# A change to a kernel

A Trainium2 kernel in Tile for eight cores. Each change is traced through the code before it is run; then its result is given, and at the end why.

## The inputs

From the reference program:

~~~python
kernel_name = 'mk_flamingo_gated_d1_seqx_r4_421739'
~~~

The reference program's inputs, by name, type and shape, before any split over the cores:

~~~text
x: bfloat16 [2, 1024, 256]
ctx_1024: bfloat16 [2, 77, 256]
fside_BxS2_0: bfloat16 [2, 77]
g_xattn: bfloat16 [1]
g_ffn: bfloat16 [1]
L0_xattn_Wq: bfloat16 [256, 1024]
L0_xattn_Wk: bfloat16 [256, 1024]
L0_xattn_Wv: bfloat16 [256, 1024]
L0_xattn_Wo: bfloat16 [1024, 256]
L0_ffn_wr: bfloat16 [256, 8]
L0_ffn_br: bfloat16 [8]
L0_ffn_w1: bfloat16 [8, 256, 1024]
L0_ffn_b1: bfloat16 [8, 1024]
L0_ffn_w2: bfloat16 [8, 1024, 256]
L0_ffn_b2: bfloat16 [8, 256]
~~~

## The kernel

This version passes the check below.

~~~python
import concourse.bass as bass
from concourse import mybir
from concourse.libnrt import CoreAddress, get_dma_mask_from_physical
from concourse.masks import make_identity
from concourse.replica_groups import logical_to_physical_core_id
F32 = mybir.dt.float32
BF = mybir.dt.bfloat16
I32 = mybir.dt.int32
F16 = mybir.dt.float16
U32 = mybir.dt.uint32
ALU = mybir.AluOpType
ACT = mybir.ActivationFunctionType
AX = mybir.AxisListType
EPS = 1e-5
def input_shard_spec():
    return {
        "x": ("core_a", ("core_b", "hbm"), None),
        "ctx_1024": ("core_a", None, None),
        "fside_BxS2_0": ("core_a", None),
    }
def kernel(tc, ins, outs):
    nc = tc.nc
    x = ins["x"][0]
    ctx = ins["ctx_1024"][0]
    S = 77
    with tc.sbuf_pool(name="sb", bufs=1) as sb, tc.psum_pool(name="ps", bufs=8) as ps, tc.manual_schedule():
        uid = [0]
        def T(shape, dt, name):
            return sb.tile(shape, dt, name=name)
        zz = T([128, 256], BF, "zz")
        def PB(dt=F32, warm=0):
            uid[0] += 1
            p = ps.tile([128, 512 if dt == F32 else 1024], dt, name=f"ps{uid[0]}", tag="ps")
            o = p[:].bitcast(F32) if dt == BF else p[:]
            for _ in range(warm):
                nc.tensor.matmul(o[:, 0:256], lhsT=zz[:, 0:128], rhs=zz[:], start=True, stop=True)
            return p
        def fill(n):
            PB(F32, n)
        xb = T([128, 2, 256], BF, "xb")
        cb = T([S, 256], BF, "cb")
        Wq = T([128, 2, 1024], BF, "Wq")
        Wk = T([128, 2, 1024], BF, "Wk")
        Wv = T([128, 2, 1024], BF, "Wv")
        Wo = T([128, 8, 256], BF, "Wo")
        W1 = T([128, 8, 2, 1024], BF, "W1")
        W2 = [T([128, 8, 4, 256], BF, f"W2{h}") for h in range(2)]
        ind = T([S, 1], BF, "ind")
        wr = T([128, 2, 8], BF, "wr")
        br = T([128, 8], BF, "br")
        b1 = T([8, 1024], BF, "b1")
        b2 = T([8, 256], BF, "b2")
        gx = T([128, 2], BF, "gx")
        xv = x.rearrange("(t p) f -> p t f", p=128)
        nc.sync.dma_start(out=xb[:, 0], in_=xv[:, 0])
        nc.scalar.dma_start(out=xb[:, 1], in_=xv[:, 1])
        nc.sync.dma_start(out=cb[:], in_=ctx)
        wkv = ins["L0_xattn_Wk"].rearrange("(k p) f -> p k f", p=128)
        wqv = ins["L0_xattn_Wq"].rearrange("(k p) f -> p k f", p=128)
        for a in range(2):
            nc.sync.dma_start(out=Wk[:, :, a * 512:a * 512 + 512], in_=wkv[:, :, a * 512:a * 512 + 512])
            (nc.sync if a else nc.scalar).dma_start(out=Wq[:, :, a * 512:a * 512 + 512], in_=wqv[:, :, a * 512:a * 512 + 512])
        nc.sync.dma_start(out=Wv[:], in_=ins["L0_xattn_Wv"].rearrange("(k p) f -> p k f", p=128))
        nc.scalar.preload_act_table(ACT.Exp)
        nc.sync.dma_start(out=ind[:], in_=ins["fside_BxS2_0"][0].rearrange("(p o) -> p o", o=1))
        nc.sync.dma_start(out=wr[:], in_=ins["L0_ffn_wr"].rearrange("(k p) e -> p k e", p=128))
        nc.sync.dma_start(out=br[:], in_=ins["L0_ffn_br"][None, :].to_broadcast([128, 8]))
        nc.sync.dma_start(out=gx[:, 0:1], in_=ins["g_xattn"][None, :].to_broadcast([128, 1]))
        nc.sync.dma_start(out=gx[:, 1:2], in_=ins["g_ffn"][None, :].to_broadcast([128, 1]))
        nc.sync.dma_start(out=Wo[:], in_=ins["L0_xattn_Wo"].rearrange("(j p) f -> p j f", p=128))
        nc.sync.dma_start(out=b1[:], in_=ins["L0_ffn_b1"][:, :])
        nc.sync.dma_start(out=b2[:], in_=ins["L0_ffn_b2"][:, :])
        for e in range(8):
            nc.sync.dma_start(out=W1[:, e], in_=ins["L0_ffn_w1"][e].rearrange("(k p) f -> p k f", p=128))
        for h in range(2):
            for e in range(8):
                nc.sync.dma_start(out=W2[h][:, e], in_=ins["L0_ffn_w2"][e, h * 512:(h + 1) * 512, :].rearrange("(k p) h -> p k h", p=128))
        nc.vector.memset(zz[:], 0.0)
        ident = T([128, 128], BF, "ident")
        make_identity(nc, ident[:])
        mhalf = T([128, 2], F32, "mhalf")
        nc.vector.memset(mhalf[:], -0.5)
        nmx = [T([128, 128], BF, f"nmx{i}") for i in range(2)]
        for t in nmx:
            nc.vector.memset(t[:], 0.0)
        vb = [T([S, 8, 65], BF, f"vb{n}") for n in range(2)]
        for t in vb:
            nc.vector.memset(t[:, :, 64:65], 1.0)
        ones = T([128, 128], BF, "ones")
        nc.vector.memset(ones[:], 1.0)
        sel = T([128, 8, S], BF, "sel")
        nc.vector.memset(sel[:], 0.0)
        E8 = T([8, 512], BF, "E8")
        nc.vector.memset(E8[:], 0.0)
        mv1 = [T([128, 2], F32, f"mv1{i}") for i in range(2)]
        st1 = [T([128, 6], F32, f"st1{i}") for i in range(2)]
        rs1 = [T([128, 1], F32, f"rs1{i}") for i in range(2)]
        ve1 = [T([128, 1], F32, f"ve1{i}") for i in range(2)]
        for i in range(2):
            nc.vector.bn_stats(out=st1[i][:], in_=xb[:, i])
            nc.vector.bn_aggr(out=mv1[i][:], in_=st1[i][:])
            nc.vector.tensor_scalar(out=ve1[i][:], in0=mv1[i][:, 1:2], scalar1=EPS, scalar2=None, op0=ALU.add)
            nc.gpsimd.tensor_tensor(out=rs1[i][:], in0=ve1[i][:], in1=mhalf[:, 0:1], op=ALU.pow)
        for s in range(2):
            v = sel[64 * s:64 * s + 64]
            nc.gpsimd.affine_select(out=v, in_=v, pattern=[[-1, 8], [0, S]], compare_op=ALU.not_equal, fill=1.0, base=0, channel_multiplier=1)
        triU = T([128, 128], BF, "triU")
        nc.gpsimd.memset(triU[:], 1.0)
        nc.gpsimd.affine_select(out=triU[:], in_=triU[:], pattern=[[1, 128]], compare_op=ALU.is_gt, fill=0.0, base=0, channel_multiplier=-1)
        iota = T([128, 8, 64], F16, "iota")
        nc.gpsimd.iota(iota[:], [[256, 8], [1, 64]], base=0, channel_multiplier=0, allow_small_or_imprecise_dtypes=True)
        iota8 = T([128, 8], F32, "iota8")
        nc.gpsimd.iota(iota8[:], [[1, 8]], base=0, channel_multiplier=0, allow_small_or_imprecise_dtypes=True)
        base = T([128, 2, 8], BF, "base")
        nc.gpsimd.iota(base[:], [[0, 2], [2, 8]], base=0, channel_multiplier=0, allow_small_or_imprecise_dtypes=True)
        e8v = E8[:].rearrange("p (e c) -> p e c", e=8)
        nc.gpsimd.affine_select(out=e8v, in_=e8v, pattern=[[-1, 8], [0, 64]], compare_op=ALU.not_equal, fill=1.0, base=0, channel_multiplier=1)
        iotaO = T([128, 2, 64], F16, "iotaO")
        nc.gpsimd.iota(iotaO[:], [[0, 2], [1, 64]], base=64, channel_multiplier=0, allow_small_or_imprecise_dtypes=True)
        pieces = [(i, h) for i in range(2) for h in range(2)]
        every = [T([64, 7, 256], BF, f"every{i}{h}") for i, h in pieces]
        identf = T([128, 128], F32, "identf")
        wrf = T([128, 2, 8], F32, "wrf")
        nc.gpsimd.tensor_copy(out=identf[:], in_=ident[:])
        nc.gpsimd.tensor_copy(out=wrf[:], in_=wr[:])
        for t in every[0:2]:
            nc.gpsimd.memset(t[:], 0.0)
        xn = [T([128, 256], BF, f"xn{i}") for i in range(2)]
        xnT = [T([128, 2, 128], BF, f"xnT{i}") for i in range(2)]
        cT = T([128, 2, S], BF, "cT")
        qT = {(i, a): T([128, 4, 128], BF, f"qT{i}{a}") for i in range(2) for a in range(2)}
        kT = [T([128, 4, S], BF, f"kT{b}") for b in range(2)]
        indf = T([S, 1], F32, "indf")
        tg = T([128, 2], F32, "tg")
        pc = PB(BF, 14)
        for k in range(2):
            nc.tensor.transpose(pc[:, k * 80:k * 80 + S], cb[:, k * 128:(k + 1) * 128], ident[0:S, 0:S])
        nc.scalar.copy(out=cT[:], in_=pc[:, 0:160].rearrange("p (k s) -> p k s", k=2)[:, :, 0:S])
        def ln1(i):
            nc.vector.tensor_scalar(out=xn[i][:], in0=xb[:, i], scalar1=mv1[i][:, 0:1], scalar2=rs1[i][:], op0=ALU.subtract, op1=ALU.mult)
            px = PB(BF)
            for k in range(2):
                nc.tensor.transpose(px[:, k * 128:k * 128 + 128], xn[i][:, k * 128:(k + 1) * 128], ident[:])
            nc.vector.tensor_copy(out=xnT[i][:], in_=px[:, 0:256].rearrange("p (k t) -> p k t", k=2))
        def kproj(b):
            p = PB()
            for j in range(4):
                for k in range(2):
                    nc.tensor.matmul(p[:, j * S:j * S + S], lhsT=Wk[:, k, (4 * b + j) * 128:(4 * b + j + 1) * 128], rhs=cT[:, k, :], start=(k == 0), stop=(k == 1))
            nc.scalar.copy(out=kT[b][:].rearrange("p j s -> p (j s)"), in_=p[:, 0:4 * S])
        def qproj(i, a):
            p = PB()
            for j in range(4):
                for k in range(2):
                    nc.tensor.matmul(p[:, j * 128:j * 128 + 128], lhsT=Wq[:, k, (4 * a + j) * 128:(4 * a + j + 1) * 128], rhs=xnT[i][:, k, :], start=(k == 0), stop=(k == 1))
            nc.scalar.copy(out=qT[i, a][:].rearrange("p j t -> p (j t)"), in_=p[:])
        pV = {}
        def vproj(n):
            pV[n] = PB()
            for k in range(2):
                nc.tensor.matmul(pV[n][0:S], lhsT=cT[:, k, :], rhs=Wv[:, k, n * 512:(n + 1) * 512], start=(k == 0), stop=(k == 1))
        def vout(n):
            nc.vector.tensor_scalar(out=vb[n][:, :, 0:64], in0=pV[n][0:S].rearrange("p (h d) -> p h d", d=64), scalar1=indf[:], scalar2=None, op0=ALU.mult)
        def q_of(i, a, jj, s):
            return qT[i, a][64 * s:64 * s + 64, jj, :]
        def k_of(a, jj, s):
            return kT[a][64 * s:64 * s + 64, jj, :]
        nmT = [T([128, 128], BF, f"nmT{i}") for i in range(2)]
        def rowmax(i, a, w=0):
            p = [PB(), PB(F32, w)]
            for jj in range(4):
                for s in range(2):
                    nc.tensor.matmul(p[s][:, jj * S:jj * S + S], lhsT=q_of(i, a, jj, s), rhs=k_of(a, jj, s), start=True, stop=True)
            for s in range(2):
                nc.vector.tensor_reduce(out=nmx[i][:, 64 * s + 4 * a:64 * s + 4 * a + 4], in_=p[s][:, 0:4 * S].rearrange("p (j s) -> p j s", s=S), axis=AX.X, op=ALU.max, negate=True)
        def nmt(i, w=0):
            pt = PB(BF, w)
            nc.tensor.transpose(pt[:, 0:128], nmx[i][:], ident[:])
            nc.scalar.copy(out=nmT[i][:], in_=pt[:, 0:128])
        pT = {(i, a, s): T([S, 4, 128], BF, f"pT{i}{a}{s}") for i in range(2) for a in range(2) for s in range(2)}
        psc = {}
        def score(i, a, w=0):
            psc[i, a] = p = [PB(), PB(F32, w)]
            for jj in range(4):
                for s in range(2):
                    nc.tensor.matmul(p[s][0:S, jj * 128:jj * 128 + 128], lhsT=k_of(a, jj, s), rhs=q_of(i, a, jj, s), start=(jj == 0), stop=False)
        def expo(i, a):
            p = psc[i, a]
            for jj in range(4):
                for s in range(2):
                    r = slice(64 * s, 64 * s + 64)
                    nc.tensor.matmul(p[s][0:S, jj * 128:jj * 128 + 128], lhsT=sel[r, 4 * a + jj, :], rhs=nmT[i][r, :], start=False, stop=(jj == 3))
            for s in range(2):
                nc.scalar.activation(pT[i, a, s][:].rearrange("p j t -> p (j t)"), p[s][0:S], ACT.Exp, scale=0.125)
        cx = {(i, a): T([128, 4, 2, 64], BF, f"cx{i}{a}") for i in range(2) for a in range(2)}
        rc = {(i, a, s): T([128, 4], F32, f"rc{i}{a}{s}") for i in range(2) for a in range(2) for s in range(2)}
        cxT = {(i, a): T([128, 4, 128], BF, f"cxT{i}{a}") for i in range(2) for a in range(2)}
        x2 = [T([128, 256], F32, f"x2{i}") for i in range(2)]
        def pv(i, a):
            p = [PB(), PB()]
            for s in range(2):
                for jj in range(4):
                    nc.tensor.matmul(p[s][:, jj * 65:jj * 65 + 65], lhsT=pT[i, a, s][:, jj, :], rhs=vb[a][:, 2 * jj + s, :], start=True, stop=True)
            v = [p[s][:, 0:260].rearrange("p (h d) -> p h d", d=65) for s in range(2)]
            for s in range(2):
                nc.vector.reciprocal(out=rc[i, a, s][:], in_=v[s][:, :, 64])
            for s in range(2):
                nc.vector.tensor_tensor(out=cx[i, a][:, :, s, :], in0=v[s][:, :, 0:64], in1=rc[i, a, s][:, :, None].to_broadcast([128, 4, 64]), op=ALU.mult)
        def cxt(i, a, copy):
            pt = PB(BF)
            for j in range(4):
                nc.tensor.transpose(pt[:, j * 128:(j + 1) * 128], cx[i, a][:, j].rearrange("p s d -> p (s d)"), ident[:])
            copy(out=cxT[i, a][:].rearrange("p j t -> p (j t)"), in_=pt[:, 0:512])
        def pair(shape, dt, name):
            return [T(shape, dt, f"{name}{i}") for i in range(2)]
        mv, st, rs, ve = pair([128, 2], F32, "mv"), pair([128, 6], F32, "st"), pair([128, 1], F32, "rs"), pair([128, 1], F32, "ve")
        nmr, tsc, sc, m8 = pair([128, 1], F32, "nmr"), pair([128, 8], F32, "tsc"), pair([128, 8], F32, "sc"), pair([128, 8], F32, "m8")
        i8, oh, jk, code = pair([128, 8], U32, "i8"), pair([128, 8], BF, "oh"), pair([128, 8], F32, "jk"), pair([128, 1], F32, "code")
        xh, xl, xn2, P = pair([128, 256], BF, "xh"), pair([128, 256], BF, "xl"), pair([128, 256], BF, "xn2_"), pair([128, 512], BF, "P")
        x2T = pair([128, 2, 128], F32, "x2T")
        cs = T([128, 8], F32, "cs")
        pw, pu, pc2 = {}, {}, {}
        ohT = T([8, 256], BF, "ohT")
        b2g = T([8, 256], BF, "b2g")
        def wo(i, a):
            if a == 0:
                pw[i] = PB()
            for j in range(4):
                nc.tensor.matmul(pw[i][:, 0:256], lhsT=cxT[i, a][:, j], rhs=Wo[:, 4 * a + j, :], start=(a == 0 and j == 0), stop=(a == 1 and j == 3))
        def wo_out(i):
            nc.vector.scalar_tensor_tensor(out=x2[i][:], in0=pw[i][:, 0:256], scalar=tg[:, 0:1], in1=xb[:, i], op0=ALU.mult, op1=ALU.add)
        def ln2(i, step):
            if step == 0:
                nc.vector.bn_stats(out=st[i][:], in_=x2[i][:])
            elif step == 1:
                nc.vector.bn_aggr(out=mv[i][:], in_=st[i][:])
            else:
                nc.vector.tensor_scalar(out=ve[i][:], in0=mv[i][:, 1:2], scalar1=EPS, scalar2=None, op0=ALU.add)
                nc.gpsimd.tensor_tensor(out=rs[i][:], in0=ve[i][:], in1=mhalf[:, 0:1], op=ALU.pow)
        def route_t(i):
            pt = PB()
            for k in range(2):
                nc.tensor.transpose(pt[:, k * 128:(k + 1) * 128], x2[i][:, k * 128:(k + 1) * 128], identf[:])
            nc.scalar.copy(out=x2T[i][:].rearrange("p k t -> p (k t)"), in_=pt[:, 0:256])
        def route_u(i):
            pu[i] = u = PB()
            for k in range(2):
                nc.tensor.matmul(u[:, 0:8], lhsT=x2T[i][:, k], rhs=wrf[:, k, :], start=(k == 0), stop=(k == 1))
        def aff(i, step):
            if step == 0:
                nc.vector.tensor_scalar(out=nmr[i][:], in0=mv[i][:, 0:1], scalar1=rs[i][:], scalar2=-1.0, op0=ALU.mult, op1=ALU.mult)
                nc.gpsimd.tensor_scalar(out=xn2[i][:], in0=x2[i][:], scalar1=rs[i][:], scalar2=nmr[i][:], op0=ALU.mult, op1=ALU.add)
            else:
                nc.vector.scalar_tensor_tensor(out=tsc[i][:], in0=cs[:], scalar=nmr[i][:], in1=br[:], op0=ALU.mult, op1=ALU.add)
        def pick(i, step):
            if step == 0:
                nc.vector.scalar_tensor_tensor(out=sc[i][:], in0=pu[i][:, 0:8], scalar=rs[i][:], in1=tsc[i][:], op0=ALU.mult, op1=ALU.add)
            elif step == 1:
                nc.vector.max(out=m8[i][:], in_=sc[i][:])
            elif step == 2:
                nc.vector.max_index(out=i8[i][:], in_max=m8[i][:], in_values=sc[i][:])
            else:
                nc.vector.tensor_scalar(out=oh[i][:], in0=iota8[:], scalar1=i8[i][:, 0:1], scalar2=None, op0=ALU.is_equal)
        def route_c(i):
            pc2[i] = c = PB()
            nc.tensor.matmul(c[:, 0:8], lhsT=ones[:], rhs=base[:, 0], start=True, stop=False)
            if i:
                nc.tensor.matmul(c[:, 0:8], lhsT=ones[:], rhs=oh[0][:], start=False, stop=False)
            nc.tensor.matmul(c[:, 0:8], lhsT=triU[:], rhs=oh[i][:], start=False, stop=True)
        def slot(i, step):
            if step == 0:
                nc.vector.scalar_tensor_tensor(out=jk[i][:], in0=pc2[i][:, 0:8], scalar=1.0, in1=oh[i][:], op0=ALU.mult, op1=ALU.mult, accum_out=code[i][:])
            else:
                nc.vector.tensor_scalar(out=P[i][:], in0=iota[:].rearrange("p e c -> p (e c)"), scalar1=code[i][:], scalar2=None, op0=ALU.is_equal)
        PT = pair([128, 4, 128], BF, "PT")
        def slot_t(i):
            pt = PB(BF)
            for g in range(4):
                nc.tensor.transpose(pt[:, g * 128:g * 128 + 128], P[i][:, g * 128:(g + 1) * 128], ident[:])
            nc.scalar.copy(out=PT[i][:].rearrange("p g t -> p (g t)"), in_=pt[:, 0:512])
        po = {}
        def residual_t():
            pt = PB(BF)
            for i in range(2):
                nc.tensor.transpose(pt[0:8, i * 128:(i + 1) * 128], oh[i][:], ident[:])
            nc.scalar.copy(out=ohT[:], in_=pt[0:8, 0:256])
        def residual(i, step):
            if step == 0:
                po[i] = PB()
                nc.tensor.matmul(po[i][:, 0:256], lhsT=ident[:], rhs=xh[i][:], start=True, stop=False)
            elif step == 1:
                nc.tensor.matmul(po[i][:, 0:256], lhsT=ident[:], rhs=xl[i][:], start=False, stop=False)
            else:
                nc.tensor.matmul(po[i][:, 0:256], lhsT=ohT[:, i * 128:(i + 1) * 128], rhs=b2g[:], start=False, stop=False)
        fill(2)
        ln1(0)
        fill(1)
        kproj(0)
        qproj(0, 0)
        ln1(1)
        kproj(1)
        qproj(0, 1)
        rowmax(0, 0)
        qproj(1, 0)
        rowmax(0, 1)
        qproj(1, 1)
        nc.scalar.copy(out=indf[:], in_=ind[:])
        nc.scalar.activation(tg[:], gx[:], ACT.Tanh)
        rowmax(1, 0)
        score(0, 0)
        nmt(0)
        rowmax(1, 1)
        expo(0, 0)
        score(0, 1)
        vproj(0)
        nmt(1)
        expo(0, 1)
        score(1, 0)
        vout(0)
        expo(1, 0)
        pv(0, 0)
        vproj(1)
        vout(1)
        score(1, 1)
        expo(1, 1)
        pv(0, 1)
        cxt(0, 0, nc.scalar.copy)
        pv(1, 0)
        cxt(0, 1, nc.scalar.copy)
        wo(0, 0)
        pv(1, 1)
        wo(0, 1)
        cxt(1, 0, nc.scalar.copy)
        wo_out(0)
        pcs = PB()
        for k in range(2):
            nc.tensor.matmul(pcs[:, 0:8], lhsT=ones[:], rhs=wr[:, k, :], start=(k == 0), stop=(k == 1))
        cxt(1, 1, nc.vector.tensor_copy)
        wo(1, 0)
        ln2(0, 0)
        nc.vector.tensor_copy(out=cs[:], in_=pcs[:, 0:8])
        ln2(0, 1)
        ln2(0, 2)
        route_t(0)
        wo(1, 1)
        wo_out(1)
        aff(0, 0)
        aff(0, 1)
        route_u(0)
        ln2(1, 0)
        pick(0, 0)
        ln2(1, 1)
        ln2(1, 2)
        pick(0, 1)
        pick(0, 2)
        pick(0, 3)
        fill(3)
        route_t(1)
        fill(2)
        route_u(1)
        route_c(0)
        aff(1, 0)
        slot(0, 0)
        aff(1, 1)
        pick(1, 0)
        slot(0, 1)
        pick(1, 1)
        pick(1, 2)
        pick(1, 3)
        nc.vector.tensor_scalar(out=b2g[:], in0=b2[:], scalar1=tg[0:8, 1:2], scalar2=None, op0=ALU.mult)
        for i in range(2):
            nc.gpsimd.tensor_copy(out=xh[i][:], in_=x2[i][:])
        for i in range(2):
            nc.gpsimd.tensor_tensor(out=xl[i][:], in0=x2[i][:], in1=xh[i][:], op=ALU.subtract)
        b1T = T([128, 8, 8], F32, "b1T")
        pb = PB(BF)
        for f in range(8):
            nc.tensor.transpose(pb[:, 8 * f:8 * f + 8], b1[:, f * 128:(f + 1) * 128], ident[0:8, 0:8])
        nc.scalar.copy(out=b1T[:].rearrange("p f e -> p (f e)"), in_=pb[:, 0:64])
        nc.scalar.preload_act_table(ACT.Gelu)
        fill(4)
        pg = [PB(), PB()]
        for k in range(2):
            nc.tensor.matmul(pg[k][:], lhsT=xn2[0][:, k * 128:(k + 1) * 128], rhs=P[0][:], start=True, stop=False)
        route_c(1)
        pn = PB()
        for i in range(2):
            nc.tensor.matmul(pn[:, 0:8], lhsT=ones[:], rhs=oh[i][:], start=(i == 0), stop=(i == 1))
        slot(1, 0)
        slot(1, 1)
        residual_t()
        slot_t(0)
        for i in range(2):
            residual(i, 0)
        xsT = [T([128, 512], BF, f"xsT{k}") for k in range(2)]
        for k in range(2):
            nc.tensor.matmul(pg[k][:], lhsT=xn2[1][:, k * 128:(k + 1) * 128], rhs=P[1][:], start=False, stop=True)
        nc.scalar.copy(out=xsT[0][:], in_=pg[0][:])
        nc.vector.tensor_copy(out=xsT[1][:], in_=pg[1][:])
        for step in (1, 2):
            for i in range(2):
                residual(i, step)
        slot_t(1)
        cm = T([128, 8], F32, "cm")
        ce = T([128, 8], U32, "ce")
        ef = T([128, 1], F32, "ef")
        oe = T([128, 8], F32, "oe")
        cA, PO = pair([128, 1], F32, "cA"), pair([128, 128], BF, "PO")
        bO = [T([128, 8, 8 >> n], F32, f"bO{n}") for n in range(4)]
        xsO = T([128, 2, 64], BF, "xsO")
        POT = T([128, 2, 128], BF, "POT")
        hO = T([128, 8, 64], BF, "hO")
        hpO = T([128, 8, 64], F32, "hpO")
        W1O = T([128, 2, 1024], BF, "W1O")
        W2O = [T([128, 4, 256], BF, f"W2O{h}") for h in range(2)]
        nc.vector.max(out=cm[:], in_=pn[:, 0:8])
        nc.vector.max_index(out=ce[:], in_max=cm[:], in_values=pn[:, 0:8])
        nc.gpsimd.tensor_copy(out=ef[:], in_=ce[:, 0:1])
        for i in range(2):
            nc.gpsimd.tensor_scalar(out=cA[i][:], in0=ef[:], scalar1=-256.0, scalar2=code[i][:], op0=ALU.mult, op1=ALU.add)
            nc.gpsimd.tensor_scalar(out=PO[i][:], in0=iotaO[:].rearrange("p s c -> p (s c)"), scalar1=cA[i][:], scalar2=None, op0=ALU.is_equal)
        nc.gpsimd.tensor_scalar(out=oe[:], in0=iota8[:], scalar1=ef[:], scalar2=None, op0=ALU.is_equal)
        nc.gpsimd.tensor_tensor(out=bO[0][:], in0=b1T[:], in1=oe[:, None, :].to_broadcast([128, 8, 8]), op=ALU.mult)
        for n in range(3):
            m = 4 >> n
            nc.gpsimd.tensor_tensor(out=bO[n + 1][:], in0=bO[n][:, :, 0:m], in1=bO[n][:, :, m:2 * m], op=ALU.add)
        def over_x():
            p = PB()
            for k in range(2):
                for i in range(2):
                    nc.tensor.matmul(p[:, 64 * k:64 * k + 64], lhsT=xn2[i][:, k * 128:(k + 1) * 128], rhs=PO[i][:, 0:64], start=(k == 0 and i == 0), stop=(k == 1 and i == 1))
            nc.scalar.copy(out=xsO[:].rearrange("p k c -> p (k c)"), in_=p[:, 0:128])
            pt = PB(BF)
            for i in range(2):
                nc.tensor.transpose(pt[:, 128 * i:128 * i + 128], PO[i][:], ident[:])
            nc.scalar.copy(out=POT[:].rearrange("p k c -> p (k c)"), in_=pt[:, 0:256])
        def over_w1():
            p = PB()
            for f in range(8):
                for k in range(2):
                    nc.tensor.matmul(p[:, 64 * f:64 * f + 64], lhsT=W1O[:, k, f * 128:(f + 1) * 128], rhs=xsO[:, k], start=(f == 0 and k == 0), stop=(f == 7 and k == 1))
            nc.vector.tensor_tensor(out=hpO[:], in0=p[:].rearrange("p (e c) -> p e c", e=8), in1=bO[3][:].to_broadcast([128, 8, 64]), op=ALU.add)
            nc.scalar.activation(hO[:], hpO[:], ACT.Gelu)
        def over_w2(k):
            for s in range(2):
                nc.tensor.matmul(pyO[64 * s:64 * s + 64, 0:256], lhsT=hO[:, 2 * k + s], rhs=W2O[k // 2][:, 2 * (k % 2) + s], start=(k == 0), stop=(k == 3))
        for t in every[2:4]:
            nc.gpsimd.memset(t[:], 0.0)
        hT = [T([128, 512], BF, f"hT{f}") for f in range(8)]
        hp = [T([128, 512], F32, f"hp{f}") for f in range(8)]
        for f in range(8):
            p = PB()
            for e in range(8):
                for k in range(2):
                    nc.tensor.matmul(p[:, 64 * e:64 * e + 64], lhsT=W1[:, e, k, f * 128:(f + 1) * 128], rhs=xsT[k][:, 64 * e:64 * e + 64], start=(e == 0 and k == 0), stop=(e == 7 and k == 1))
            nc.vector.tensor_tensor(out=hp[f][:].rearrange("p (e c) -> p e c", e=8), in0=p[:].rearrange("p (e c) -> p e c", e=8), in1=b1T[:, f, :, None].to_broadcast([128, 8, 64]), op=ALU.add)
            nc.scalar.activation(hT[f][:], hp[f][:], ACT.Gelu)
            if f == 3:
                over_x()
            if f == 3:
                ev = nc.vector.value_load(ce[0:1, 0:1], min_val=0, max_val=7)
                nc.vector.tensor_copy(out=W1O[:], in_=W1[:, bass.ds(ev, 1)].rearrange("p o k f -> p (o k) f"))
        over_w1()
        def over_copy(h):
            nc.vector.tensor_copy(out=W2O[h][:], in_=W2[h][:, bass.ds(ev, 1)].rearrange("p o k h -> p (o k) h"))
        over_copy(0)
        yb = [T([128, 256], BF, f"yb{g}") for g in range(4)]
        py = [PB() for g in range(4)]
        def w2(k, g):
            for s in range(2):
                nc.tensor.matmul(py[g][64 * s:64 * s + 64, 0:256], lhsT=hT[k][:, g * 128 + 64 * s:g * 128 + 64 * s + 64], rhs=W2[k // 4][:, 2 * g + s, k % 4], start=(k == 0), stop=(k == 7))
        pyO = PB()
        ybO = T([128, 256], BF, "ybO")
        fo = [T([128, 256], BF, f"fo{i}") for i in range(2)]
        def back(pt, y, last=False):
            for i in range(2):
                for s in range(2):
                    nc.tensor.matmul(po[i][64 * s:64 * s + 64, 0:256], lhsT=pt[i][:, 64 * s:64 * s + 64], rhs=y[:], start=False, stop=last)
        def slots(g):
            back([PT[i][:, g] for i in range(2)], yb[g], last=(g == 3))
        for k in range(4):
            for g in range(4):
                w2(k, g)
        for k in range(2):
            over_w2(k)
        for g in range(4):
            for k in range(4, 8):
                w2(k, g)
            if g % 2:
                nc.vector.tensor_scalar(out=yb[g][:], in0=py[g][:, 0:256], scalar1=tg[:, 1:2], scalar2=None, op0=ALU.mult)
            else:
                nc.scalar.activation(yb[g][:], py[g][:, 0:256], ACT.Copy, scale=tg[:, 1:2])
            if g:
                slots(g - 1)
            if g == 1:
                over_copy(1)
            if g == 2:
                for k in range(2, 4):
                    over_w2(k)
                nc.scalar.activation(ybO[:], pyO[:, 0:256], ACT.Copy, scale=tg[:, 1:2])
        back([POT[:, i] for i in range(2)], ybO)
        slots(3)
        nc.vector.tensor_copy(out=fo[0][:], in_=po[0][:, 0:256])
        nc.scalar.copy(out=fo[1][:], in_=po[1][:, 0:256])
        rows = outs[0][:, :, :].flatten_outer_dims()
        ov = rows.rearrange("(r t p) f -> p r t f", p=128, t=2)
        oh4 = rows.rearrange("(r t h p) f -> h p r t f", p=64, t=2, h=2)
        with tc.collective(replica_groups=[list(range(8))], shared_outs=[t[:] for t in every], sems=4) as cc:
            for arm in tc.SwitchCoreId([mybir.EngineType.Pool], n=128):
                rank = arm.logical % 8
                first = logical_to_physical_core_id(arm.logical - rank)
                if rank:
                    to = CoreAddress.from_physical(first)
                    mask = get_dma_mask_from_physical(arm.pa.phys, first)
                    for n, (i, h) in enumerate(pieces):
                        cc.remote_dma(every[n][:, rank - 1], fo[i][64 * h:64 * h + 64, :], remote_sem=cc.sems[n], pid=to.pnc, routing_id=to.rid, dma_engine_mask=mask)
                else:
                    total = sum(bin(get_dma_mask_from_physical(logical_to_physical_core_id(arm.logical + r), arm.pa.phys)).count("1") for r in range(1, 8))
                    cc.wait_entry_barrier(synchronizes=[t[:] for t in every])
                    for n in range(4):
                        cc.wait_inc(cc.sems[n], total, acquire=[every[n][:]])
        for i in range(2):
            nc.scalar.dma_start(out=ov[:, 0, i], in_=fo[i][:])
        for n, (i, h) in enumerate(pieces):
            nc.sync.dma_start(out=oh4[h, :, 1:8, i], in_=every[n][:])
~~~

## The check

Each version is built for the chip and then run in the instruction-level simulator with its race detector on. The run must end, and the outputs must be finite and agree with the reference within bounds. A version can fail by a data race, a semaphore race, a deadlock, NaN or inf, wrong values, a read of memory that it has not written, or a refusal by the build. The simulator fills memory that was never written with NaN and refuses most reads of bytes that still belong to an earlier tile. Tile gives a tile its slot at its first write; tiles of one tag take their slots in the order in which the code first writes them, while other ready work may be reordered; a deadlock over slots is found when the kernel is built.

## Change 1, to the kernel above

~~~diff
--- before.py
+++ after.py
@@ -119,6 +119,8 @@
         nc.gpsimd.iota(iotaO[:], [[0, 2], [1, 64]], base=64, channel_multiplier=0, allow_small_or_imprecise_dtypes=True)
         pieces = [(i, h) for i in range(2) for h in range(2)]
         every = [T([64, 7, 256], BF, f"every{i}{h}") for i, h in pieces]
+        thr = T([128, 3, 8], F32, "thr")
+        nc.gpsimd.iota(thr[:], [[64, 3], [0, 8]], base=64, channel_multiplier=0, allow_small_or_imprecise_dtypes=True)
         identf = T([128, 128], F32, "identf")
         wrf = T([128, 2, 8], F32, "wrf")
         nc.gpsimd.tensor_copy(out=identf[:], in_=ident[:])
@@ -336,13 +338,13 @@
         for k in range(2):
             nc.tensor.matmul(pcs[:, 0:8], lhsT=ones[:], rhs=wr[:, k, :], start=(k == 0), stop=(k == 1))
         cxt(1, 1, nc.vector.tensor_copy)
+        route_t(0)
         wo(1, 0)
+        wo(1, 1)
         ln2(0, 0)
         nc.vector.tensor_copy(out=cs[:], in_=pcs[:, 0:8])
         ln2(0, 1)
         ln2(0, 2)
-        route_t(0)
-        wo(1, 1)
         wo_out(1)
         aff(0, 0)
         aff(0, 1)
@@ -401,49 +403,82 @@
             for i in range(2):
                 residual(i, step)
         slot_t(1)
+        v24 = T([128, 3, 8], F32, "v24")
         cm = T([128, 8], F32, "cm")
         ce = T([128, 8], U32, "ce")
-        ef = T([128, 1], F32, "ef")
-        oe = T([128, 8], F32, "oe")
-        cA, PO = pair([128, 1], F32, "cA"), pair([128, 128], BF, "PO")
-        bO = [T([128, 8, 8 >> n], F32, f"bO{n}") for n in range(4)]
-        xsO = T([128, 2, 64], BF, "xsO")
-        POT = T([128, 2, 128], BF, "POT")
-        hO = T([128, 8, 64], BF, "hO")
-        hpO = T([128, 8, 64], F32, "hpO")
-        W1O = T([128, 2, 1024], BF, "W1O")
-        W2O = [T([128, 4, 256], BF, f"W2O{h}") for h in range(2)]
-        nc.vector.max(out=cm[:], in_=pn[:, 0:8])
-        nc.vector.max_index(out=ce[:], in_max=cm[:], in_values=pn[:, 0:8])
-        nc.gpsimd.tensor_copy(out=ef[:], in_=ce[:, 0:1])
-        for i in range(2):
-            nc.gpsimd.tensor_scalar(out=cA[i][:], in0=ef[:], scalar1=-256.0, scalar2=code[i][:], op0=ALU.mult, op1=ALU.add)
-            nc.gpsimd.tensor_scalar(out=PO[i][:], in0=iotaO[:].rearrange("p s c -> p (s c)"), scalar1=cA[i][:], scalar2=None, op0=ALU.is_equal)
-        nc.gpsimd.tensor_scalar(out=oe[:], in0=iota8[:], scalar1=ef[:], scalar2=None, op0=ALU.is_equal)
-        nc.gpsimd.tensor_tensor(out=bO[0][:], in0=b1T[:], in1=oe[:, None, :].to_broadcast([128, 8, 8]), op=ALU.mult)
-        for n in range(3):
-            m = 4 >> n
-            nc.gpsimd.tensor_tensor(out=bO[n + 1][:], in0=bO[n][:, :, 0:m], in1=bO[n][:, :, m:2 * m], op=ALU.add)
-        def over_x():
-            p = PB()
-            for k in range(2):
+        more = T([128, 1], I32, "more")
+        nc.vector.tensor_tensor(out=v24[:], in0=pn[:, None, 0:8].to_broadcast([128, 3, 8]), in1=thr[:], op=ALU.subtract)
+        nc.vector.max(out=cm[:], in_=v24[:].rearrange("p j e -> p (j e)"))
+        nc.vector.max_index(out=ce[:], in_max=cm[:], in_values=v24[:].rearrange("p j e -> p (j e)"))
+        class Block:
+            def __init__(self, n):
+                self.n = n
+                self.ef, self.oe = T([128, 1], F32, f"ef{n}"), T([128, 8], F32, f"oe{n}")
+                self.c, self.P = pair([128, 1], F32, f"c{n}_"), pair([128, 128], BF, f"P{n}_")
+                self.b = [T([128, 8, 8 >> m], F32, f"b{n}{m}") for m in range(4)]
+                self.xs = T([128, 2, 64], BF, f"xs{n}")
+                self.PT = T([128, 2, 128], BF, f"PT{n}_")
+                self.h, self.hp = T([128, 8, 64], BF, f"h{n}"), T([128, 8, 64], F32, f"hp{n}")
+                self.W1 = T([128, 2, 1024], BF, f"W1{n}")
+                self.W2 = [T([128, 4, 256], BF, f"W2{n}{h}") for h in range(2)]
+                self.y = T([128, 256], BF, f"y{n}")
+            def find(self, eng):
+                eng.tensor_copy(out=self.ef[:], in_=ce[:, self.n:self.n + 1])
+                self.e = ce
+                sh = self.ef
+                if self.n:
+                    j, e, sh = (T([128, 1], F32, f"{v}{self.n}") for v in ("j", "e", "sh"))
+                    g = T([128, 1], F32, f"g{self.n}")
+                    self.e = T([128, 8], U32, f"eu{self.n}")
+                    eng.tensor_scalar(out=g[:], in0=self.ef[:], scalar1=8.0, scalar2=None, op0=ALU.is_ge)
+                    eng.tensor_scalar(out=j[:], in0=self.ef[:], scalar1=16.0, scalar2=g[:], op0=ALU.is_ge, op1=ALU.add)
+                    eng.tensor_scalar(out=g[:], in0=j[:], scalar1=-8.0, scalar2=self.ef[:], op0=ALU.mult, op1=ALU.add)
+                    eng.tensor_copy(out=self.ef[:], in_=g[:])
+                    eng.tensor_copy(out=self.e[:, self.n:self.n + 1], in_=g[:])
+                    eng.tensor_scalar(out=sh[:], in0=j[:], scalar1=0.25, scalar2=g[:], op0=ALU.mult, op1=ALU.add)
                 for i in range(2):
-                    nc.tensor.matmul(p[:, 64 * k:64 * k + 64], lhsT=xn2[i][:, k * 128:(k + 1) * 128], rhs=PO[i][:, 0:64], start=(k == 0 and i == 0), stop=(k == 1 and i == 1))
-            nc.scalar.copy(out=xsO[:].rearrange("p k c -> p (k c)"), in_=p[:, 0:128])
-            pt = PB(BF)
-            for i in range(2):
-                nc.tensor.transpose(pt[:, 128 * i:128 * i + 128], PO[i][:], ident[:])
-            nc.scalar.copy(out=POT[:].rearrange("p k c -> p (k c)"), in_=pt[:, 0:256])
-        def over_w1():
-            p = PB()
-            for f in range(8):
+                    eng.tensor_scalar(out=self.c[i][:], in0=sh[:], scalar1=-256.0, scalar2=code[i][:], op0=ALU.mult, op1=ALU.add)
+                    eng.tensor_scalar(out=self.P[i][:], in0=iotaO[:].rearrange("p s c -> p (s c)"), scalar1=self.c[i][:], scalar2=None, op0=ALU.is_equal)
+                eng.tensor_scalar(out=self.oe[:], in0=iota8[:], scalar1=self.ef[:], scalar2=None, op0=ALU.is_equal)
+                eng.tensor_tensor(out=self.b[0][:], in0=b1T[:], in1=self.oe[:, None, :].to_broadcast([128, 8, 8]), op=ALU.mult)
+                for n in range(3):
+                    m = 4 >> n
+                    eng.tensor_tensor(out=self.b[n + 1][:], in0=self.b[n][:, :, 0:m], in1=self.b[n][:, :, m:2 * m], op=ALU.add)
+            def gather(self):
+                p = PB()
                 for k in range(2):
-                    nc.tensor.matmul(p[:, 64 * f:64 * f + 64], lhsT=W1O[:, k, f * 128:(f + 1) * 128], rhs=xsO[:, k], start=(f == 0 and k == 0), stop=(f == 7 and k == 1))
-            nc.vector.tensor_tensor(out=hpO[:], in0=p[:].rearrange("p (e c) -> p e c", e=8), in1=bO[3][:].to_broadcast([128, 8, 64]), op=ALU.add)
-            nc.scalar.activation(hO[:], hpO[:], ACT.Gelu)
-        def over_w2(k):
-            for s in range(2):
-                nc.tensor.matmul(pyO[64 * s:64 * s + 64, 0:256], lhsT=hO[:, 2 * k + s], rhs=W2O[k // 2][:, 2 * (k % 2) + s], start=(k == 0), stop=(k == 3))
+                    for i in range(2):
+                        nc.tensor.matmul(p[:, 64 * k:64 * k + 64], lhsT=xn2[i][:, k * 128:(k + 1) * 128], rhs=self.P[i][:, 0:64], start=(k == 0 and i == 0), stop=(k == 1 and i == 1))
+                nc.scalar.copy(out=self.xs[:].rearrange("p k c -> p (k c)"), in_=p[:, 0:128])
+                pt = PB(BF)
+                for i in range(2):
+                    nc.tensor.transpose(pt[:, 128 * i:128 * i + 128], self.P[i][:], ident[:])
+                nc.scalar.copy(out=self.PT[:].rearrange("p k c -> p (k c)"), in_=pt[:, 0:256])
+            def copy_w1(self):
+                self.ev = nc.vector.value_load(self.e[0:1, self.n:self.n + 1], min_val=0, max_val=7)
+                nc.vector.tensor_copy(out=self.W1[:], in_=W1[:, bass.ds(self.ev, 1)].rearrange("p o k f -> p (o k) f"))
+            def copy_w2(self, h):
+                nc.vector.tensor_copy(out=self.W2[h][:], in_=W2[h][:, bass.ds(self.ev, 1)].rearrange("p o k h -> p (o k) h"))
+            def w1(self):
+                p = PB()
+                for f in range(8):
+                    for k in range(2):
+                        nc.tensor.matmul(p[:, 64 * f:64 * f + 64], lhsT=self.W1[:, k, f * 128:(f + 1) * 128], rhs=self.xs[:, k], start=(f == 0 and k == 0), stop=(f == 7 and k == 1))
+                nc.vector.tensor_tensor(out=self.hp[:], in0=p[:].rearrange("p (e c) -> p e c", e=8), in1=self.b[3][:].to_broadcast([128, 8, 64]), op=ALU.add)
+                nc.scalar.activation(self.h[:], self.hp[:], ACT.Gelu)
+            def w2(self, half):
+                if half == 0:
+                    self.py = PB()
+                for k in range(2 * half, 2 * half + 2):
+                    for s in range(2):
+                        nc.tensor.matmul(self.py[64 * s:64 * s + 64, 0:256], lhsT=self.h[:, 2 * k + s], rhs=self.W2[half][:, 2 * (k - 2 * half) + s], start=(k == 0), stop=(k == 3))
+                if half:
+                    nc.scalar.activation(self.y[:], self.py[:, 0:256], ACT.Copy, scale=tg[:, 1:2])
+            def back(self):
+                back([self.PT[:, i] for i in range(2)], self.y)
+        blk = Block(0)
+        blk.find(nc.gpsimd)
+        nc.vector.tensor_scalar(out=more[:], in0=cm[:, 1:2], scalar1=0.0, scalar2=None, op0=ALU.is_gt)
         for t in every[2:4]:
             nc.gpsimd.memset(t[:], 0.0)
         hT = [T([128, 512], BF, f"hT{f}") for f in range(8)]
@@ -456,21 +491,15 @@
             nc.vector.tensor_tensor(out=hp[f][:].rearrange("p (e c) -> p e c", e=8), in0=p[:].rearrange("p (e c) -> p e c", e=8), in1=b1T[:, f, :, None].to_broadcast([128, 8, 64]), op=ALU.add)
             nc.scalar.activation(hT[f][:], hp[f][:], ACT.Gelu)
             if f == 3:
-                over_x()
-            if f == 3:
-                ev = nc.vector.value_load(ce[0:1, 0:1], min_val=0, max_val=7)
-                nc.vector.tensor_copy(out=W1O[:], in_=W1[:, bass.ds(ev, 1)].rearrange("p o k f -> p (o k) f"))
-        over_w1()
-        def over_copy(h):
-            nc.vector.tensor_copy(out=W2O[h][:], in_=W2[h][:, bass.ds(ev, 1)].rearrange("p o k h -> p (o k) h"))
-        over_copy(0)
+                blk.gather()
+                blk.copy_w1()
+        blk.w1()
+        blk.copy_w2(0)
         yb = [T([128, 256], BF, f"yb{g}") for g in range(4)]
         py = [PB() for g in range(4)]
         def w2(k, g):
             for s in range(2):
                 nc.tensor.matmul(py[g][64 * s:64 * s + 64, 0:256], lhsT=hT[k][:, g * 128 + 64 * s:g * 128 + 64 * s + 64], rhs=W2[k // 4][:, 2 * g + s, k % 4], start=(k == 0), stop=(k == 7))
-        pyO = PB()
-        ybO = T([128, 256], BF, "ybO")
         fo = [T([128, 256], BF, f"fo{i}") for i in range(2)]
         def back(pt, y, last=False):
             for i in range(2):
@@ -481,8 +510,18 @@
         for k in range(4):
             for g in range(4):
                 w2(k, g)
-        for k in range(2):
-            over_w2(k)
+        blk.w2(0)
+        with tc.If(nc.values_load(more[0:1, 0:1], engines=[mybir.EngineType.PE, mybir.EngineType.DVE, mybir.EngineType.Activation], min_val=0, max_val=1) > 0):
+            for n in (1, 2):
+                rare = Block(n)
+                rare.find(nc.vector)
+                rare.gather()
+                rare.copy_w1()
+                rare.w1()
+                for half in range(2):
+                    rare.copy_w2(half)
+                    rare.w2(half)
+                rare.back()
         for g in range(4):
             for k in range(4, 8):
                 w2(k, g)
@@ -493,12 +532,10 @@
             if g:
                 slots(g - 1)
             if g == 1:
-                over_copy(1)
+                blk.copy_w2(1)
             if g == 2:
-                for k in range(2, 4):
-                    over_w2(k)
-                nc.scalar.activation(ybO[:], pyO[:, 0:256], ACT.Copy, scale=tg[:, 1:2])
-        back([POT[:, i] for i in range(2)], ybO)
+                blk.w2(1)
+        blk.back()
         slots(3)
         nc.vector.tensor_copy(out=fo[0][:], in_=po[0][:, 0:256])
         nc.scalar.copy(out=fo[1][:], in_=po[1][:, 0:256])
~~~

### Trace

1. Hunks in order.
 - Set-up: adds `thr` [128,3,8] F32, written by a GpSimd iota.
 - Middle: `route_t(0)` moves ahead of `wo(1, 0)`, and `wo(1, 1)` ahead of `ln2(0, 0)`; this touches tag "ps", x2T[0] and pw[1].
 - Overflow: adds `v24`, `more` and class `Block`, replacing ef/oe/cA/PO/bO/xsO/POT/hO/hpO/W1O/W2O. The maximum is now over 24 values.
 - Loop f: `blk.gather()`, `blk.copy_w1()`, then `blk.w1()` and `blk.copy_w2(0)`.
 - `pyO` and `ybO` go; `blk.w2(0)` makes its own bank. A `tc.If` holds Blocks 1 and 2 on PE, DVE and Activation.
 - Tail: `blk.copy_w2(1)`, `blk.w2(1)`, `blk.back()`.

2. Does the moved `route_t(0)` read x2[0] too early? `wo_out(0)` writes it on DVE before the pcs matmuls, and Tile tracks that edge. `wo(1, 1)` needs cxT[1,1], written by `cxt(1, 1, nc.vector.tensor_copy)` above it. DVE reaches `wo_out(0)` and that copy without needing anything PE issues after them, so there is no cycle. pw[1], pcs and the transpose bank are three of eight.

3. Values of `thr`: pattern [[64,3],[0,8]], base 64 gives 64, 128, 192, each eight times. `v24` is count(e) minus 64(j+1). Operands: one PSUM input and one SBUF input on VectorE, which is within the Trainium skill's limit of one PSUM tensor input. GpSimd touches only thr, and the later `blk.find(nc.gpsimd)` reads ce, code, iotaO, iota8 and b1T, all SBUF.

4. Does ce[:,0] still lie in 0..7? For one expert the j=0 value exceeds j=1 by 64, so the top index is 8·0+e. `min_val=0, max_val=7` holds and Block 0 selects the same expert as before. `sh = self.ef` gives code − 256e, and iotaO starts at 64, so slots 64..127 match the old block.

5. Decode for n=1 or 2, index 11 (j=1, e=3): g=1; j=0+1=1; g=−8+11=3; ef=3; eu=3; sh=0.25+3. Then c = code−768−64, so code ranks 128..191 match 64..127 of iotaO. Index 19 gives j=2, g=3, sh=3.5. Each of g, j, sh and eu's column n is written before its read; eu's other columns are never read. The decode is right.

6. Does a rare block that covers a non-positive value add garbage? No token then has a matching rank, so P and PT are zero; y is finite, and `back` adds zero. Exact ties would rest on how max_index names equal values, on which the Trainium skill does not say. The earlier kernel handled one overflow block and passed, so on these inputs `more` is probably 0 and the body skipped.

7. Python scope: inside the method `back`, the call `back([...], self.y)` resolves to the kernel's function, because class scope is not searched from a method. It is defined before `blk.back()` and before the If. `W1[:, bass.ds(...)]` is likewise the outer tensor. In `find`, loop variable n is local; reads of the block number use `self.n`.

8. Banks at the If: po[0], po[1], py[0..3] and blk.py hold seven. Trip n=1: gather's p takes the eighth and frees it after the scalar copy; pt takes it and frees it; w1's p frees after the DVE add; self.py frees after the activation to y. Trip n=2 repeats. No later PB exists. The open groups in py are in other banks, and `back` uses start=False on po, so no flag clears a partial sum.

9. Engines in the If: matmuls and transposes on PE, copies and gelu on Activation, find and weight copies on DVE. The list `PE, DVE, Activation` covers them; no Pool or DMA instruction is inside. `values_load` itself is not printed.

10. Names. Block's `f"hp{n}"` makes hp0, hp1, hp2, and the FFN list makes `f"hp{f}"`, hp0..hp7. Both are 2048 bytes per partition. Is this a deadlock with bufs=1? If the tag follows the name, the slot goes by first write: hp[0] is written at f=0, read by its gelu, then released; `blk.w1()` writes blk.hp after the loop. Blocks 1 and 2 come later still, when hp[1] and hp[2] are dead. blk.hp is never needed before hp[0]. This order is acyclic. Other names (P0_0, PT0_, W200, b00, eu1) are new. Whether the builder accepts a repeated name is not printed.

11. Space, bytes per partition, tiles rounded to 32. zz, xb, cb 2048; Wq, Wk, Wv 12288; Wo 4096; W1 32768; W2 32768: 83968. ind, wr, br, gx 128, b1 2048, b2 512: 86656. ident 256, mhalf 32, nmx 512, vb 2112, ones 256, sel 1248, E8 1024, first statistics 256: 92352. triU 256, iota 1024, iota8 and base 64, iotaO 256, every 14336, identf 512, wrf 64: 108864.

12. xn, xnT 2048, cT 320, qT 4096, kT 1280, indf, tg 64: 116672. nmT 512, pT 8192, cx 4096, rc 256, cxT 4096, x2 2048: 135872. Twelve small pairs 768, xh, xl, xn2 3072, P 2048, x2T 2048, cs 32, ohT, b2g 1024, PT 2048: 146912. b1T 256, xsT 2048, hT 8192, hp 16384, yb 2048, fo 1024: 176864. thr, v24 192, cm, ce, more 96: 177152.

13. One Block without hp: ef, oe 64; c 64; P 512; b 256+128+64+32=480; xs 256; PT 512; h 1024; W1 4096; W2 4096; y 512: 11616. Three make 34848, total 212000; j, e, sh, g, eu for two blocks 320: 212320. The Trainium skill gives 224 KiB active less 16 KiB scratch, about 208 KiB. That leaves about 500 bytes if hp shares slots. Separate hp slots would add 6144 and reach 218464, over the limit.

14. Sharing is what a tag defaulting to the given name does, so the sum fits narrowly; unseen constants could eat those bytes.

15. Ordering of `more`: written from cm[:,1:2] by DVE, before the loads; Tile orders the cross-engine reads. PE, DVE and Activation branch on the same value.

16. Weighing: data flow, slots and values hold on the printed lines. The riskiest new access is Block's hp in a slot of the FFN's hp, closed by `blk.w1()` coming after the f loop; the same sharing keeps space within bounds. A build refusal over space or the repeated name is the main danger. The forecast is a pass with limited confidence.

Verdict before the run: it passes the check (chance of passing: 66 in 100).

### Result

The version deadlocked.

~~~text
concourse.bass_interp.DeadlockException: Deadlock detected!
Tile ps81_1108 (needed by I-1068, BassTileConditionalBlock from kernel.py::514) is waiting for a slot of tag 'ps' of pool 'ps' (bufs=8); only 7 of that tag's slots are held (by ps62_743, ps63_745, ps76_1013, ps77_1014, ps78_1015, ps79_1016, ps80_1051), but this control-flow block can't start until as many are free as its body uses.
If the tiles on a line above must be live at the same time, raise bufs= for their tag or give some of them another tag.
Core 0, ins I-1257, InstMatmult from kernel.py::502 deadlocked waiting for instruction I-1068, BassTileConditionalBlock from kernel.py::514 to start in instruction I-1257
Core 0, ins I-1258, InstMatmult from kernel.py::502 deadlocked waiting for instruction I-1257, InstMatmult from kernel.py::502 to start in instruction I-1258
Core 0, ins I-1259, InstMatmult from kernel.py::502 deadlocked waiting for instruction I-1258, InstMatmult from kernel.py::502 to start in instruction I-1259
Core 0, ins I-1262, InstMatmult from kernel.py::502 deadlocked waiting for instruction I-1261, InstMatmult from /op
~~~

## Trying a fix

The block I-1068 waits for `ps` slots, beginning with ps81_1108, while 7 of 8 are held. Counted from the code these are the two `po` tiles, the four `py` tiles and ps80, `blk.py`. One slot is free. The `tc.If` body added by the change calls `PB` four times per trip, twice in `gather` and once each in `w1` and `w2`, so eight times. The message demands the body's slots before it starts; step 8 counted only one live tile at a time. How the eight calls are counted is not printed, but it exceeds one. All seven held banks hold sums still needed later. The body must therefore own one tile: both rare blocks share it, bf16 for the transposes and bitcast to F32 otherwise. Moving the `If` would not free `po`, which `back` needs, and is not tried here. The message is cut after I-1262.

~~~diff
--- before.py
+++ after.py
@@ -445,11 +445,14 @@
                     m = 4 >> n
                     eng.tensor_tensor(out=self.b[n + 1][:], in0=self.b[n][:, :, 0:m], in1=self.b[n][:, :, m:2 * m], op=ALU.add)
+            bank = None
+            def bank32(self):
+                return PB() if self.bank is None else self.bank[:].bitcast(F32)
             def gather(self):
-                p = PB()
+                p = self.bank32()
                 for k in range(2):
                     for i in range(2):
                         nc.tensor.matmul(p[:, 64 * k:64 * k + 64], lhsT=xn2[i][:, k * 128:(k + 1) * 128], rhs=self.P[i][:, 0:64], start=(k == 0 and i == 0), stop=(k == 1 and i == 1))
                 nc.scalar.copy(out=self.xs[:].rearrange("p k c -> p (k c)"), in_=p[:, 0:128])
-                pt = PB(BF)
+                pt = PB(BF) if self.bank is None else self.bank
                 for i in range(2):
                     nc.tensor.transpose(pt[:, 128 * i:128 * i + 128], self.P[i][:], ident[:])
@@ -461,13 +464,13 @@
                 nc.vector.tensor_copy(out=self.W2[h][:], in_=W2[h][:, bass.ds(self.ev, 1)].rearrange("p o k h -> p (o k) h"))
             def w1(self):
-                p = PB()
+                p = self.bank32()
                 for f in range(8):
                     for k in range(2):
                         nc.tensor.matmul(p[:, 64 * f:64 * f + 64], lhsT=self.W1[:, k, f * 128:(f + 1) * 128], rhs=self.xs[:, k], start=(f == 0 and k == 0), stop=(f == 7 and k == 1))
-                nc.vector.tensor_tensor(out=self.hp[:], in0=p[:].rearrange("p (e c) -> p e c", e=8), in1=self.b[3][:].to_broadcast([128, 8, 64]), op=ALU.add)
+                nc.vector.tensor_tensor(out=self.hp[:], in0=p[:, 0:512].rearrange("p (e c) -> p e c", e=8), in1=self.b[3][:].to_broadcast([128, 8, 64]), op=ALU.add)
                 nc.scalar.activation(self.h[:], self.hp[:], ACT.Gelu)
             def w2(self, half):
                 if half == 0:
-                    self.py = PB()
+                    self.py = self.bank32()
                 for k in range(2 * half, 2 * half + 2):
                     for s in range(2):
@@ -513,6 +516,8 @@
         blk.w2(0)
         with tc.If(nc.values_load(more[0:1, 0:1], engines=[mybir.EngineType.PE, mybir.EngineType.DVE, mybir.EngineType.Activation], min_val=0, max_val=1) > 0):
+            bank = PB(BF)
             for n in (1, 2):
                 rare = Block(n)
+                rare.bank = bank
                 rare.find(nc.vector)
                 rare.gather()
~~~

The body now allocates one `ps` tile, and seven held plus one makes eight, so the block can start. Each reuse of the bank follows the last read of its earlier content, which Tile orders, and each F32 use begins with `start=True`. The bitcast follows the one in `PB`. SBUF is unchanged; its narrow total, the repeated `hp` names or another fault behind the deadlock could still fail the run. Chance of passing: 80 in 100.

The patched version passed the check.

The run confirms that a body with one shared `ps` tile starts beside the seven held; the patched version was not run on a chip. "The body must therefore own one tile" is too strong: one tile first written before the `If` and shared could likely serve as well, untested. The patch cures the fault and keeps the change. The value of `more` is not printed, so the pass shows that the block can be scheduled, not that its body ran and gave right values. No hunk was tested alone.

## Why change 1 failed

A Tile `If` is scheduled as one discrete unit, by Tile's description, and by the message it starts only when the slots its body uses are free. The four `py` tiles and `blk.py`, released only after the `If`, cannot supply them. Before the change no conditional block stood here: the overflow code took its banks in straight code, where each `PB` waits only for its own slot, so one free slot could serve several tiles in turn.

On a chip. The build stops while the instructions are being ordered, so no program exists and nothing reaches a chip.

The trace in hindsight. Step 8 went wrong. It counted seven held banks correctly, then let the body run through the last one tile at a time: "gather's p takes the eighth and frees it after the scalar copy; pt takes it". That assumed the `If` could start with one free slot as straight code can, and no line was quoted for it. Setting the body's `PB` calls against the one free slot would have shown the risk.

Step 6 leaned on `more` being probably 0; the slots are ordered at build time, whatever its value. Step 16 ranked space and the repeated `hp` name as the main dangers. The patched version keeps those tiles and names and passed, so neither stops the build there.

To carry over. When a change puts tile allocations inside a Tile `If`, count the tiles that the whole body first writes per tag and, to be safe, have as many slots free at its entry; tiles released only after the `If` count as held. The rule on free slots comes from the message, the discrete-unit scheduling from Tile's description. The two builds show that a body with eight `PB` calls asks for more than one slot and that a body with one call fits in one; how a body with several calls is counted is not printed, so the number of its tiles is the safe count.
